# A change to a kernel

A Trainium2 kernel in raw Bass. Each change is traced through the code before it is run; then its result is given, and at the end why.

## The inputs

From the reference program:

~~~python
kernel_name = 'mk_xattn_ffn_d2_seqx_r8_c8d6c7'
~~~

The reference program's inputs, by name, type and shape:

~~~text
x: float32 [8, 256, 128]
ctx_1024: float32 [8, 64, 128]
mask_Bx1x1xS2_ik0: int32 [8, 1, 1, 64]
mask_1x1xSxS2_ik0: int32 [1, 1, 256, 64]
L0_xattn_Wq: float32 [128, 128]
L0_xattn_Wk: float32 [128, 128]
L0_xattn_Wv: float32 [128, 128]
L0_xattn_Wp: float32 [128, 128]
L0_xattn_bp: float32 [128]
L0_ffn_Wg: float32 [128, 16]
L0_ffn_bg: float32 [16]
L0_ffn_bias: float32 [16]
L0_ffn_W1: float32 [16, 128, 256]
L0_ffn_b1: float32 [16, 256]
L0_ffn_W2: float32 [16, 256, 128]
L0_ffn_b2: float32 [16, 128]
L1_xattn_Wq: float32 [128, 128]
L1_xattn_bq: float32 [128]
L1_xattn_Wk: float32 [128, 128]
L1_xattn_bk: float32 [128]
L1_xattn_Wv: float32 [128, 128]
L1_xattn_bv: float32 [128]
L1_ffn_Wg: float32 [128, 8]
L1_ffn_W1: float32 [8, 128, 512]
L1_ffn_b1: float32 [8, 512]
L1_ffn_W2: float32 [8, 512, 128]
L1_ffn_b2: float32 [8, 128]
~~~

## The kernel

This version passes the check below. Parts that the changes do not touch are left out, as marked.

~~~python
from contextlib import ExitStack
import concourse.bass as bass
from concourse import mybir
ALU = mybir.AluOpType
ACT = mybir.ActivationFunctionType
AX = mybir.AxisListType
F32 = mybir.dt.float32
BF16 = mybir.dt.bfloat16
I32 = mybir.dt.int32
U32 = mybir.dt.uint32
P = 128
B, S, D = 8, 256, 128
S2 = 64
H, DH = 16, 8
TOK = B * S
NT = TOK // P
QT = S // P
NC = H // 2
# ... lines 19 to 23 left out
KR = NP * 2 * DH
MASK = 2.0 ** 100
E0N, F0 = 16, 256
UP0 = TOK
REG0 = 2 * TOK + P
PAD0 = E0N * REG0
U = 8
NB0 = 2 * TOK // P + E0N
E1N, F1, CAP = 8, 512, 256
UP1 = 2 * CAP
REG1 = 3 * CAP
ROW = D + 1
# ... lines 36 to 38 left out
def tensors(nc, ctx):
    m = Named()
    def sb(name, shape, dt=F32):
        return ctx.enter_context(nc.sbuf_tensor(name, shape, dt))
    m.ident = sb("ident", [P, P])
    m.identb = sb("identb", [P, P], BF16)
    m.upper = sb("upper", [P, P], BF16)
    m.upperf = sb("upperf", [P, P])
    m.onesb = sb("onesb", [P, P], BF16)
    m.sel = sb("sel", [80, NC, P], BF16)
    m.hmask = sb("hmask", [KR, 2])
    m.iota_e = sb("iota_e", [P, E0N])
# ... lines 51 to 57 stand in the diff
    m.wp = sb("wp", [P, P])
    m.bp = sb("bp", [P, P])
    m.bq = sb("bq", [P, 1])
    m.bk = sb("bk", [P, 1])
    m.bv = sb("bv", [P, P])
    m.wg0 = sb("wg0", [P, E0N])
    m.bg0 = sb("bg0", [P, 2, E0N])
    m.bgs = sb("bgs", [P, E0N])
    m.wg1 = sb("wg1", [P, E1N])
    m.w1_0 = sb("w1_0", [P, E0N * F0])
    m.w2_0 = sb("w2_0", [P, 2, E0N * D])
    m.b1_0 = sb("b1_0", [P, E0N, 2])
    m.b2_0 = sb("b2_0", [P, E0N * D])
    m.b1_1 = sb("b1_1", [P, E1N, 4])
    m.x = sb("x", [P, NT, D])
    m.ctxr = sb("ctxr", [P, 4, P])
    m.ctxT = sb("ctxT", [P, 512])
# ... lines 75 to 77 left out
    m.krep = sb("krep", [KR, NC, B, S2], BF16)
    m.mi = sb("mi", [P, 2, S2], I32)
# ... lines 80 to 85 stand in the diff
    m.st = sb("st", [P, 2, 2, QT, 6])
    m.mv = sb("mv", [P, 2, 2, QT, 2])
# ... lines 88 to 103 left out
    m.pT = sb("pT", [P, NC, S])
# ... lines 105 to 123 left out
    m.wa = sb("wa", [P, NT, E1N])
    m.wb = sb("wb", [P, NT])
# ... lines 126 to 138 stand in the diff
    m.xb = sb("xb", [P, 8, ROW])
    m.xbT = sb("xbT", [P, 2, S])
    m.hb = sb("hb", [P, 2, F0])
    m.hT = sb("hT", [P, 2, 4 * S])
# ... lines 143 to 145 left out
    m.ps = [ctx.enter_context(nc.psum_tensor(f"ps{i}", [P, 512], F32)) for i in range(8)]
    m.w1_1 = m.w1_0[:, :].rearrange("p (e f) -> p e f", e=E1N)
    m.w2_1 = m.w2_0[:, :, :].rearrange("p g (e d) -> p (g e d)", e=E0N).rearrange("p (e g d) -> p e g d", e=E1N, g=4)
# ... lines 149 to 161 stand in the diff
        m = tensors(nc, ctx)
        xs0 = nc.dram_tensor("xs0", [PAD0 + P, ROW], F32).ap()
        xs1 = nc.dram_tensor("xs1", [E1N * REG1, ROW], F32).ap()
        ys = [nc.dram_tensor(f"ys{L}", [2 * TOK, D], F32).ap() for L in (0, 1)]
        PA, PT_, PO, PM, PJ, PG = m.ps[0:2], m.ps[2:4], m.ps[4], m.ps[5], m.ps[6], m.ps[7]
        sem = Named()
        sem.in_q = ctx.enter_context(nc.semaphore("in_q"))
        sem.in_l1 = ctx.enter_context(nc.semaphore("in_l1"))
        sem.in_small = ctx.enter_context(nc.semaphore("in_small"))
        sem.zero_ok = ctx.enter_context(nc.semaphore("zero_ok"))
# ... lines 172 to 180 stand in the diff
        sem.in_ffn = ctx.enter_context(nc.semaphore("in_ffn"))
        sem.in_w1 = ctx.enter_context(nc.semaphore("in_w1"))
        sem.filled = ctx.enter_context(nc.semaphore("filled"))
        sem.v_step = ctx.enter_context(nc.semaphore("v_step"))
        sem.a_step = ctx.enter_context(nc.semaphore("a_step"))
        sem.g_step = ctx.enter_context(nc.semaphore("g_step"))
        sem.ctx_ps = ctx.enter_context(nc.semaphore("ctx_ps"))
        sem.ctx_ok = ctx.enter_context(nc.semaphore("ctx_ok"))
        sem.k_ps = ctx.enter_context(nc.semaphore("k_ps"))
        sem.k_split = ctx.enter_context(nc.semaphore("k_split"))
        sem.krep_in = ctx.enter_context(nc.semaphore("krep_in"))
        sem.kst_ok = ctx.enter_context(nc.semaphore("kst_ok"))
        sem.v_ps = ctx.enter_context(nc.semaphore("v_ps"))
        sem.v_ok = ctx.enter_context(nc.semaphore("v_ok"))
        sem.sub_ps = ctx.enter_context(nc.semaphore("sub_ps"))
        sem.keep_ok = ctx.enter_context(nc.semaphore("keep_ok"))
        sem.live_ps = ctx.enter_context(nc.semaphore("live_ps"))
        sem.live_ok = ctx.enter_context(nc.semaphore("live_ok"))
        sem.var1 = ctx.enter_context(nc.semaphore("var1"))
        sem.guess1 = ctx.enter_context(nc.semaphore("guess1"))
        sem.xn_ok = ctx.enter_context(nc.semaphore("xn_ok"))
        sem.xn_ps = ctx.enter_context(nc.semaphore("xn_ps"))
        sem.xnT_ok = ctx.enter_context(nc.semaphore("xnT_ok"))
        sem.q_ps = ctx.enter_context(nc.semaphore("q_ps"))
        sem.qf_ok = ctx.enter_context(nc.semaphore("qf_ok"))
        sem.qh_ok = ctx.enter_context(nc.semaphore("qh_ok"))
        sem.qr_ok = ctx.enter_context(nc.semaphore("qr_ok"))
        sem.qm_ok = ctx.enter_context(nc.semaphore("qm_ok"))
        sem.ql_ok = ctx.enter_context(nc.semaphore("ql_ok"))
        sem.a_ps = ctx.enter_context(nc.semaphore("a_ps"))
        sem.mx_ok = ctx.enter_context(nc.semaphore("mx_ok"))
        sem.mx_ps = ctx.enter_context(nc.semaphore("mx_ps"))
        sem.rm_ok = ctx.enter_context(nc.semaphore("rm_ok"))
        sem.t_ps = ctx.enter_context(nc.semaphore("t_ps"))
        sem.pT_ok = ctx.enter_context(nc.semaphore("pT_ok"))
        sem.o_ps = ctx.enter_context(nc.semaphore("o_ps"))
        sem.oT_ok = ctx.enter_context(nc.semaphore("oT_ok"))
        sem.on_ps = ctx.enter_context(nc.semaphore("on_ps"))
        sem.att_ok = ctx.enter_context(nc.semaphore("att_ok"))
        sem.at_ps = ctx.enter_context(nc.semaphore("at_ps"))
        sem.attT_ok = ctx.enter_context(nc.semaphore("attT_ok"))
        sem.pj_ps = ctx.enter_context(nc.semaphore("pj_ps"))
        sem.x1_ok = ctx.enter_context(nc.semaphore("x1_ok"))
        sem.var2 = ctx.enter_context(nc.semaphore("var2"))
        sem.guess2 = ctx.enter_context(nc.semaphore("guess2"))
        sem.xl_ok = ctx.enter_context(nc.semaphore("xl_ok"))
        sem.xl2_ok = ctx.enter_context(nc.semaphore("xl2_ok"))
        sem.xl_ps = ctx.enter_context(nc.semaphore("xl_ps"))
        sem.xlT_ok = ctx.enter_context(nc.semaphore("xlT_ok"))
        sem.lg_ps = ctx.enter_context(nc.semaphore("lg_ps"))
        sem.lg_ok = ctx.enter_context(nc.semaphore("lg_ok"))
        sem.oh_ok = ctx.enter_context(nc.semaphore("oh_ok"))
        sem.rank_ps = ctx.enter_context(nc.semaphore("rank_ps"))
        sem.slot_ok = ctx.enter_context(nc.semaphore("slot_ok"))
        sem.cnt_ps = ctx.enter_context(nc.semaphore("cnt_ps"))
        sem.gate_d = ctx.enter_context(nc.semaphore("gate_d"))
        sem.gate_e = ctx.enter_context(nc.semaphore("gate_e"))
        sem.gate_ok = ctx.enter_context(nc.semaphore("gate_ok"))
        sem.table_ok = ctx.enter_context(nc.semaphore("table_ok"))
        sem.pad_ok = ctx.enter_context(nc.semaphore("pad_ok"))
        sem.padded = ctx.enter_context(nc.semaphore("padded"))
        sem.mbc_ok = ctx.enter_context(nc.semaphore("mbc_ok"))
        sem.bx_ps = ctx.enter_context(nc.semaphore("bx_ps"))
        sem.bxT_ok = ctx.enter_context(nc.semaphore("bxT_ok"))
        sem.place_ok = ctx.enter_context(nc.semaphore("place_ok"))
        sem.bh_ps = ctx.enter_context(nc.semaphore("bh_ps"))
        sem.bw_ok = ctx.enter_context(nc.semaphore("bw_ok"))
        sem.bh_ok = ctx.enter_context(nc.semaphore("bh_ok"))
        sem.by_ps = ctx.enter_context(nc.semaphore("by_ps"))
        sem.by_ok = ctx.enter_context(nc.semaphore("by_ok"))
        sem.ex_ps = ctx.enter_context(nc.semaphore("ex_ps"))
        sem.exT_ok = ctx.enter_context(nc.semaphore("exT_ok"))
        sem.eh_ps = ctx.enter_context(nc.semaphore("eh_ps"))
        sem.ehT_ok = ctx.enter_context(nc.semaphore("ehT_ok"))
        sem.ey_ps = ctx.enter_context(nc.semaphore("ey_ps"))
        sem.ey_ok = ctx.enter_context(nc.semaphore("ey_ok"))
        sem.eb_in = ctx.enter_context(nc.semaphore("eb_in"))
        sem.xo_ok = ctx.enter_context(nc.semaphore("xo_ok"))
        sem.stored = ctx.enter_context(nc.semaphore("stored"))
# ... lines 260 to 265 left out
        wq, wk, wv, vb = m.wq, m.wk, m.wv, m.vb
        EN = [E0N, E1N]
        block = ctx.enter_context(nc.Block())
        def wait(eng, which, value):
            if not isinstance(value, int) or value > 0:
                eng.wait_ge(which, value)
        def eight(engine, table, j, top):
# ... lines 273 to 278 stand in the diff
                    if 0 <= i + lead < B:
                        stage(L, i + lead, *more)
        def store(sp, b):
            sp.wait_ge(sem.xo_ok, b + 1)
            sp.dma_start(out.rearrange("b s d -> (b s) d")[b * S:(b + 1) * S, :].rearrange("(t p) d -> p t d", p=P),
# ... lines 284 to 298 stand in the diff
                                 (m.w2_0[:, 0, EE * D:(EE + 2) * D].rearrange("p (e d) -> p e d", e=2), a["L0_ffn_W2"][E, 0:P, :].rearrange("e f d -> f e d")),
                                 (m.w2_0[:, 1, EE * D:(EE + 2) * D].rearrange("p (e d) -> p e d", e=2), a["L0_ffn_W2"][E, P:2 * P, :].rearrange("e f d -> f e d")),
                                 (m.b2_0[:, EE * D:(EE + 2) * D], a["L0_ffn_b2"][E].rearrange("e d -> (e d)").partition_broadcast(P))):
                    sp.dma_start(dst, src).then_inc(sem.in_ffn, 16)
            def fill(L, b):
                if b == 0:
                    sp.wait_ge(sem.in_const, 16 * 8)
                    sp.wait_ge(sem.zero_ok, 1)
                    sp.dma_start(xs0[PAD0:PAD0 + P, :], m.padrow[:, 0:ROW]).then_inc(sem.filled, 16)
                sp.dma_start(xs1[b * REG1 + CAP:b * REG1 + 2 * CAP, :].rearrange("(p r) d -> p (r d)", r=2),
                             m.padrow[:]).then_inc(sem.filled, 16)
# ... lines 310 to 313 left out
            def k_rows(L):
                for i, part in enumerate(K_PART):
                    sp.wait_ge(sem.k_split, 3 * L + part + 1)
                    if i == 0 and L == 1:
                        sp.wait_ge(sem.kst_ok, 1)
                    sp.dma_start(m.krep[16 * i:16 * i + 16, :, :, :].rearrange("r c b k -> r c (b k)"),
# ... lines 320 to 325 stand in the diff
                if n >= 3:
                    sp.wait_ge(sem.t_ps, 4 * (n - 2))
                for i, part in enumerate(Q_PART):
                    sp.wait_ge(ready[part], n + 1)
                    sp.dma_start(m.qst[16 * i:16 * i + 16, n % 3, :, :], src[part][:, n % 2, :]).then_inc(qst_in[n % 3], 16)
            def back_rows(L, b):
                n = B * L + b
                if b == 0:
                    for done in back[L]:
                        sp.wait_ge(done, 16 * (NB0 if L == 0 else 2 * E1N) // len(back[L]))
                if n >= 2:
                    sp.wait_ge(sem.mbc_ok, n - 1)
                for k in range(2):
                    sp.dma_start(m.yl[:, n % 2, k, :, :],
# ... lines 340 to 353 stand in the diff
            sp.wait_ge(sem.padded, 16 * E0N)
            sp.wait_ge(sem.filled, 16 * (1 + E1N + 4))
            def load_block(j, u, wait):
# ... lines 357 to 361 left out
                sp.dma_start(m.xb[:, u, :], xs0[bass.ds(r, P), :]).then_inc(xb_in[u], 16)
# ... lines 363 to 365 left out
            sp.wait_ge(sem.by_ok, NB0)
# ... lines 367 to 377 left out
            for e in range(E1N):
# ... lines 379 to 381 left out
                for h in range(2):
                    sp.dma_start(m.xb[:, 2 * (e % 4) + h, :], xs1[bass.ds(r + h * P, P), :]).then_inc(xb_in[e % 4], 16)
# ... lines 384 to 388 left out
            sp.wait_ge(sem.stored, 16 * B)
# ... lines 390 to 424 stand in the diff
                    pe.wait_ge(read[bank][0], read[bank][1])
            def xn_transpose(L, b):
# ... lines 427 to 430 left out
                for t in range(QT):
                    i = pe.transpose(PM[:, t * P:(t + 1) * P], m.xn[:, n % 2, t, :], m.ident[:])
                i.then_inc(sem.xn_ps, 1)
# ... lines 434 to 440 stand in the diff
                mm(PJ[:, 0:S], wq[L][:], m.xnT[:, n % 2, :]).then_inc(sem.q_ps, 1)
# ... lines 442 to 455 left out
                i.then_inc(sem.a_ps, 1)
# ... lines 457 to 462 stand in the diff
                    i = pe.transpose(PG[:, :].bitcast(BF16)[64:64 + H, S + t * P:S + (t + 1) * P], m.mx[:, n % 2, t, :], m.identb[:])
                i.then_inc(sem.mx_ps, 1)
            def scores_T(L, b, u):
# ... lines 466 to 471 stand in the diff
                    o = PT_[u % 2][:, c * S:(c + 1) * S]
                    mm(o, m.sel[:, 2 * u + c, :], m.rm[:, n % 2, :], start=(c == 0), stop=False, skip_group_check=True)
                    i = mm(o, m.kst[:, b, 2 * u + c, :, :], m.qst[:, n % 3, 2 * u + c, :], start=False, stop=True,
                           skip_group_check=True)
# ... lines 476 to 483 stand in the diff
                for c in range(NC):
# ... lines 485 to 505 left out
                read["PJ"] = (sem.x1_ok, b + 1)
# ... lines 507 to 521 left out
                read["PG"] = (sem.oh_ok, n + 1)
# ... lines 523 to 526 left out
            def ranks(L, b):
# ... lines 528 to 530 left out
                read["PG"] = (sem.slot_ok, n + 1)
# ... lines 532 to 536 left out
                mm(o[1], m.onesb[:], m.s1[:, n % 2, :, 0:EN[L]], start=False, stop=True, skip_group_check=True).then_inc(sem.rank_ps, 1)
            def counts(L):
                pe.wait_ge(sem.slot_ok, B * (L + 1))
                mm(PG[:, 0:2 * EN[L]], m.onesb[:], m.s2[:, (B - 1) % 3, :, 0:EN[L]]).then_inc(sem.cnt_ps, 1)
            def order(L):
                o = [(xn_transpose, 2), (scores_T, 0, 0), (scores_T, 0, 1), (q_product, 2)]
                if L == 0:
                    o += [(att_transpose, -1), (scores, 1, 0), (ranks, -2), (scores_T, 0, 2), (project, -1)]
                else:
# ... lines 546 to 555 stand in the diff
                    pe.wait_ge(xb_in[u], (s - u) * (16 // U) + 16)
                    pe.transpose(m.ps[u % 2][:, 0:P], m.xb[:, u, 0:D], m.ident[:]).then_inc(sem.bx_ps, 1)
# ... lines 558 to 617 left out
        def _(dve):
            done = [0]
            def then(i):
                done[0] += 1
                i.then_inc(sem.v_step, 1)
                dve.wait_ge(sem.v_step, done[0])
            tt, ts, stt, copy = dve.tensor_tensor, dve.tensor_scalar, dve.scalar_tensor_tensor, dve.tensor_copy
            dve.memset(m.onesb[:], 1.0)
# ... lines 626 to 635 stand in the diff
                    dve.wait_ge(sem.t_ps, 4 * B)
# ... lines 637 to 639 left out
            def split_keys(L):
                if L == 1:
                    dve.wait_ge(sem.in_l1, 16 * 6)
                    dve.wait_ge(sem.krep_in, 16 * NP)
                dve.wait_ge(sem.k_ps, L + 1)
                then(ts(m.kf[:], [PA[1], PT_[0]][L][:], m.bk[:, 0:1] if L else 0.0, None, ALU.add))
                copy(m.kh[:], m.kf[:]).then_inc(sem.k_split, 1)
                dve.wait_ge(sem.k_split, 3 * L + 1)
                then(tt(m.kr[:], m.kf[:], m.kh[:], ALU.subtract))
                copy(m.km[:], m.kr[:]).then_inc(sem.k_split, 1)
                dve.wait_ge(sem.k_split, 3 * L + 2)
                tt(m.kl[:], m.kr[:], m.km[:], ALU.subtract).then_inc(sem.k_split, 1)
            def split_values(L):
                if L == 1:
                    dve.wait_ge(sem.in_l1, 16 * 6)
                for g in range(2):
# ... lines 656 to 662 stand in the diff
                        else:
# ... lines 664 to 686 stand in the diff
                    i = dve.bn_stats(st[:, n % 2, t, :], m.x[:, 2 * b + t, :])
# ... lines 688 to 691 left out
                ts(ve[:, n % 2, :], mv[:, n % 2, :, 1], EPS, None, ALU.add).then_inc(ready, 1)
# ... lines 693 to 710 left out
            def statistics1(L, b):
                if L == 0:
# ... lines 713 to 720 stand in the diff
                root(0, n, sem.guess1)
# ... lines 722 to 726 left out
            def q_biased(L, b):
                n = B * L + b
                dve.wait_ge(sem.q_ps, n + 1)
                stt(m.qf[:, n % 2, :], PJ[:, 0:S], m.bq[:, 0:1], m.live[:, b, :], ALU.add, ALU.mult).then_inc(sem.qf_ok, 1)
            def q_rest(L, b):
                n = B * L + b
                dve.wait_ge(sem.qh_ok, n + 1)
                src = m.qf[:, n % 2, :] if L else PJ[:, 0:S]
# ... lines 735 to 757 left out
            def residual(L, b):
                n = B * L + b
                x = m.x[:, 2 * b:2 * b + 2, :]
                if L == 0:
                    dve.wait_ge(sem.pj_ps, b + 1)
                    dve.wait_ge(sem.xp_ok, b + 1)
                    add = PJ[:, 0:S].rearrange("p (t d) -> p t d", t=QT)
                else:
                    dve.wait_ge(sem.att_ok, n + 1)
                    add = m.att[:, n % 2, :, :, :].rearrange("p (t c) h d -> p t (c h d)", t=QT)
# ... lines 768 to 783 left out
            def choose(L, b):
                n, E = B * L + b, EN[L]
                dve.wait_ge(sem.lg_ps, n + 1)
                lg, src = m.lg[:, 2 * b:2 * b + 2, 0:E], PG[:, 0:2 * E].rearrange("p (t e) -> p t e", t=QT)
# ... lines 788 to 799 left out
            def places(L, b):
                n, E = B * L + b, EN[L]
# ... lines 802 to 810 left out
                dst = m.slot[:, 2 * b:2 * b + 2, :]
# ... lines 812 to 817 left out
            def gates(L):
                v0, v1 = m.v8[:, :, 0], m.v8[:, :, 1]
                w0, w1 = m.wt[:, 0, :], m.wt[:, 1, :]
                if L == 1:
                    tt(m.wa[:], m.lg[:, :, 0:E1N], m.v8[:, :, 0:1].broadcast_to([P, NT, E1N]), ALU.subtract)
                tt(m.wd[:], v1, v0, ALU.subtract).then_inc(sem.gate_d, 1)
                dve.wait_ge(sem.gate_e, L + 1)
                if L == 0:
                    then(ts(m.wb[:], m.wc[:], 1.0, None, ALU.add))
                    then(dve.reciprocal(w0, m.wb[:]))
                    then(tt(w1, m.wc[:], w0, ALU.mult))
                else:
                    then(dve.tensor_reduce(m.wb[:], m.wa[:], AX.X, ALU.add))
                    then(dve.reciprocal(m.we[:], m.wb[:]))
                    then(tt(m.wc[:], m.wc[:], m.we[:], ALU.mult))
                    then(stt(m.wb[:], m.we[:], 1e-9, m.wc[:], ALU.add, ALU.add))
                    then(dve.reciprocal(m.wd[:], m.wb[:]))
                    tt(w0, m.we[:], m.wd[:], ALU.mult)
                    then(tt(w1, m.wc[:], m.wd[:], ALU.mult))
# ... lines 837 to 885 stand in the diff
                        expert.extend(eight(mybir.EngineType.DVE, m.blk_e, s, E0N - 1))
                    wait(dve, sem.bh_ps, s - 1)
                    copy(m.w1b[:, u % 2, :], m.w1_0[:, bass.ds(expert[s] * F0, F0)]).then_inc(sem.bw_ok, 1)
                    dve.wait_ge(sem.bx_ps, s + 1)
                    copy(m.place[:, s:s + 1], m.xb[:, u, D:ROW].bitcast(I32)).then_inc(sem.place_ok, 1)
                if first <= 2 <= last:
# ... lines 892 to 895 left out
                    dve.tensor_tensor(m.yb[:, v, :], m.ps[6 + (u - 2) % 2][:, 0:D],
                                      m.b2_0[:, bass.ds(e * D, D)], ALU.add).then_inc(sem.by_ok, 1)
            dve.wait_ge(sem.in_ffn, 16 * 4 * B)
            dve.wait_ge(sem.table_ok, 1)
# ... lines 900 to 908 stand in the diff
                if e >= 4:
# ... lines 910 to 917 left out
        def _(act):
            fn = act.activation
            def copy(o, i):
                return fn(o, i, ACT.Copy)
# ... lines 922 to 966 left out
            def attT(L, b):
                act.wait_ge(sem.at_ps, b + 1)
                wait(act, sem.pj_ps, b - 1)
                copy(m.attT[:, b % 2, :], PM[:, 0:S]).then_inc(sem.attT_ok, 1)
            def xlT(L, b):
# ... lines 972 to 974 left out
                copy(m.xlT[:, n % 2, :], PM[:, 0:S]).then_inc(sem.xlT_ok, 1)
            def order(L):
                return [(xnT, 2), (weights, 0, 0), (weights, 0, 1), (q_high, 2)] + ([(attT, -1)] if L == 0 else []) + [
                    (q_middle, 2), (guess1, 3), (weights, 0, 2), (weights, 0, 3), (guess2, -1), (sums, 0), (xlT, -1), (maxima, 1)]
            def gates(L):
                act.wait_ge(sem.gate_d, L + 1)
                if L == 1:
# ... lines 982 to 1004 stand in the diff
                if first <= 0:
                    act.wait_ge(sem.bx_ps, s + 1)
                    wait(act, sem.bh_ps, s - 1)
                    copy(m.xbT[:, u % 2, 0:P], m.ps[u % 2][:, 0:P]).then_inc(sem.bxT_ok, 1)
# ... lines 1009 to 1039 left out
        def _(pool):
# ... lines 1041 to 1067 left out
            i.then_inc(sem.vb_ok, 1)
            pool.wait_ge(sem.vb_ok, 1)
            pool.memset(m.zero, 0.0).then_inc(sem.zero_ok, 1)
            pool.wait_ge(sem.keep_ok, 1)
            pool.wait_ge(sem.sub_ok, 1)
# ... lines 1073 to 1083 stand in the diff
                pool.wait_ge(sem.xn_ok, b + 1)
                x = m.x[:, 2 * b:2 * b + 2, :]
                pool.tensor_tensor(x, x, m.bp[:].unsqueeze(1).broadcast_to([P, QT, D]), ALU.add).then_inc(sem.xp_ok, 1)
# ... lines 1087 to 1103 left out
def constants():
    import numpy as np
    sel = np.zeros((80, NC, 2, S2), np.float32)
# ... lines 1107 to 1111 left out
    hmask = np.zeros((KR, 2), np.float32)
    for r in range(KR):
        hmask[r, r % 16 // DH] = 1.0
    ids = (p[:, None, None] + P * np.arange(NT)[None, :, None] + TOK * np.arange(2)[None, None, :]).astype(np.int32)
    side = np.zeros((P, 3, QT, 2), np.float32)
# ... lines 1117 to 1120 left out
    pad.view(np.int32)[:, :, D] = SKIP
    return {"c_ident": np.eye(P, dtype=np.float32), "c_upper": np.triu(np.ones((P, P), np.float32), 1),
# ... lines 1123 to 1129 stand in the diff
    from concourse.bass_utils import run_bass_kernel_spmd
    nc = bacc.Bacc("TRN2", target_bir_lowering=False, num_devices=1)
# ... lines 1132 to 1134 left out
    for L in (0, 1):
# ... lines 1136 to 1150 left out
~~~

## The check

Each version is built for the chip and then run in the instruction-level simulator with its race detector on. The run must end, and the outputs must be finite and agree with the reference within bounds. A version can fail by a data race, a semaphore race, a deadlock, NaN or inf, wrong values, a read of memory that it has not written, or a refusal by the build. The simulator fills memory that was never written with NaN and refuses most reads of bytes that still belong to an earlier tile.

## Change 1, to the kernel above

~~~diff
--- before.py
+++ after.py
@@ -51,7 +51,7 @@
     m.ids = sb("ids", [P, NT, 2], I32)
     m.side = sb("side", [P, 3, QT, 2])
     m.padrow = sb("padrow", [P, 2 * ROW])
-    m.grid = sb("grid", [1, NB0, E0N])
+    m.number = sb("number", [P, 1])
     m.wq, m.wk, m.wv = ([sb(f"{w}{L}", [P, P]) for L in (0, 1)] for w in ("wq", "wk", "wv"))
     m.vb = [sb(f"vb{L}", [P, B, NC, 32]) for L in (0, 1)]
     m.kst = sb("kst", [KR, B, NC, 2, S2], BF16)
@@ -80,6 +80,7 @@
     m.mf = sb("mf", [P, 2, S2])
     m.pi = sb("pi", [S2, B], I32)
     m.pf = sb("pf", [S2, B])
+    m.keep = sb("keep", [S2, B, S], BF16)
     m.subT = sb("subT", [S2, S])
     m.live = sb("live", [P, B, S], BF16)
     m.mb = sb("mb", [S2, B, S], BF16)
@@ -126,13 +127,13 @@
     m.wc = sb("wc", [P, NT])
     m.wd = sb("wd", [P, NT])
     m.we = sb("we", [P, NT])
-    m.cnt = sb("cnt", [1, 2, E0N])
-    m.tb = sb("tb", [1, 8, E0N])
-    m.be = sb("be", [1, NB0])
-    m.br = sb("br", [1, NB0])
-    m.bs = sb("bs", [1, NB0])
-    m.tot = sb("tot", [1, E0N], I32)
-    m.toi = sb("toi", [1, E0N], I32)
+    m.cnt = sb("cnt", [P, 2, E0N])
+    m.tb = sb("tb", [P, 10, E0N])
+    m.be = sb("be", [P, 2])
+    m.br = sb("br", [P, 2])
+    m.bs = sb("bs", [P, 2])
+    m.tot = sb("tot", [P, E0N], I32)
+    m.toi = sb("toi", [P, E0N], I32)
     m.blk_e = sb("blk_e", [1, NB0], I32)
     m.blk_r = sb("blk_r", [1, NB0], I32)
     m.pad_r = sb("pad_r", [1, E0N], I32)
@@ -149,13 +150,10 @@
     m.b2_1 = m.b2_0[:, 0:E1N * D]
     m.yl = m.hT[:, 0, :].rearrange("p (n k t d) -> p n k t d", n=2, k=2, t=QT)
     m.zero = m.hT[:, 0, :]
-    m.keep = m.hT[0:S2, 1, :].bitcast(BF16).rearrange("p (b q) -> p b q", b=B)
     m.kf = m.xbT[:, :, :].rearrange("p n q -> p (n q)")
     m.kr = m.hb[:, :, :].rearrange("p n q -> p (n q)")
     m.self32 = m.pT[0:80, 0:4, :].rearrange("p c q -> p (c q)")
     m.ctxD = m.pT[:, 4:8, :].rearrange("p c q -> p (c q)").rearrange("p (b k) -> p b k", b=B)
-    m.tc = m.pT[0:1, 0:3, :].rearrange("p c q -> p (c q)").rearrange("p (j e) -> p j e", e=E0N)
-    m.td = m.pT[0:1, 3:6, :].rearrange("p c q -> p (c q)").rearrange("p (j e) -> p j e", e=E0N)
     return m
 def mixture_kernel(nc, a, out):
     with ExitStack() as ctx:
@@ -172,9 +170,12 @@
         sem.vb_ok = ctx.enter_context(nc.semaphore("vb_ok"))
         sem.sub_ok = ctx.enter_context(nc.semaphore("sub_ok"))
         sem.xp_ok = ctx.enter_context(nc.semaphore("xp_ok"))
-        sem.mb_ok = ctx.enter_context(nc.semaphore("mb_ok"))
         sem.v0_ok = ctx.enter_context(nc.semaphore("v0_ok"))
-        sem.mb0_ok = ctx.enter_context(nc.semaphore("mb0_ok"))
+        sem.row_ok = ctx.enter_context(nc.semaphore("row_ok"))
+        sem.row_ps = ctx.enter_context(nc.semaphore("row_ps"))
+        sem.sel_ok = ctx.enter_context(nc.semaphore("sel_ok"))
+        sem.ctxD_ok = ctx.enter_context(nc.semaphore("ctxD_ok"))
+        sem.in_place = ctx.enter_context(nc.semaphore("in_place"))
         sem.in_const = ctx.enter_context(nc.semaphore("in_const"))
         sem.in_ctx = ctx.enter_context(nc.semaphore("in_ctx"))
         sem.in_mask = ctx.enter_context(nc.semaphore("in_mask"))
@@ -273,6 +274,9 @@
             return nc.values_load_multi_w_load_instructions(
                 table[0:1, j:j + 8], engines=[engine], min_val=0, max_val=top,
                 skip_runtime_bounds_check_because="table() bounds them")[1]
+        def pads(eng, engine, e):
+            for r in eight(engine, m.pad_r, e, PAD0):
+                eng.dma_start(xs0[bass.ds(r, P), :], m.padrow[:, 0:ROW]).then_inc(sem.padded, 16)
         def steps(L, order, first=-3, end=B + 2):
             for i in range(first, end):
                 for stage, lead, *more in order:
@@ -284,15 +288,16 @@
                          m.x[:, 2 * b:2 * b + 2, :]).then_inc(sem.stored, 16)
         @block.sync
         def _(sp):
-            for dst, src in ((m.ident[:], a["c_ident"]),
-                             (m.ctxr[:], a["ctx_1024"].rearrange("b k d -> (b k) d").rearrange("(t p) d -> p t d", p=P)),
-                             (wk[0][:], a["L0_xattn_Wk"]), (wv[0][:], a["L0_xattn_Wv"])):
-                sp.dma_start(dst, src).then_inc(sem.in_ctx, 16)
             def load_x(g):
                 sp.dma_start(m.x[:, 4 * g:4 * g + 4, :], a["x"].rearrange("b s d -> (b s) d")[2 * g * S:2 * (g + 1) * S, :]
                              .rearrange("(t p) d -> p t d", p=P)).then_inc(in_x[g], 16)
+            for dst, src in ((m.ident[:], a["c_ident"]),
+                             (m.ctxr[:], a["ctx_1024"].rearrange("b k d -> (b k) d").rearrange("(t p) d -> p t d", p=P)),
+                             (wk[0][:], a["L0_xattn_Wk"])):
+                sp.dma_start(dst, src).then_inc(sem.in_ctx, 16)
             load_x(0)
             sp.dma_start(wq[0][:], a["L0_xattn_Wq"]).then_inc(sem.in_q, 16)
+            sp.dma_start(wv[0][:], a["L0_xattn_Wv"]).then_inc(sem.in_q, 16)
             def ffn_weights(L, b):
                 E, EE = slice(2 * b, 2 * b + 2), 2 * b
                 for dst, src in ((m.w1_0[:, EE * F0:(EE + 2) * F0].rearrange("p (e f) -> p e f", e=2), a["L0_ffn_W1"][E].rearrange("e d f -> d e f")),
@@ -320,6 +325,9 @@
                                  [m.kh, m.km, m.kl][part][:, :]).then_inc(sem.krep_in, 16)
             k_rows(0)
             load_x(1)
+            for dst, src in ((m.ids[:], a["c_ids"]), (m.side[:], a["c_side"]), (m.padrow[:], a["c_pad"]),
+                             (m.iota_e[:], a["c_iota"]), (m.number[:], a["c_number"])):
+                sp.dma_start(dst, src).then_inc(sem.in_place, 16)
             def q_rows(L, b):
                 n = B * L + b
                 src, ready = [m.qh, m.qm, m.ql], [sem.qh_ok, sem.qm_ok, sem.ql_ok]
@@ -340,14 +348,21 @@
                                  ys[L][k * TOK + b * S:k * TOK + (b + 1) * S, :].rearrange("(t p) d -> p t d", p=P)
                                  ).then_inc(yl_in[n % 2], 16)
             steps(0, [(q_rows, 2)], end=-1)
+            for dst, src in ((wk[1][:], a["L1_xattn_Wk"]), (wv[1][:], a["L1_xattn_Wv"]), (m.bk[:], a["L1_xattn_bk"]),
+                             (m.bv[:], a["L1_xattn_bv"].partition_broadcast(P)), (m.bq[:], a["L1_xattn_bq"]), (wq[1][:], a["L1_xattn_Wq"])):
+                sp.dma_start(dst, src).then_inc(sem.in_l1, 16)
+            for dst, src in ((m.bp[:], a["L0_xattn_bp"].partition_broadcast(P)), (m.wp[:], a["L0_xattn_Wp"]),
+                             (m.wg0[:], a["L0_ffn_Wg"]), (m.bg0[:, 0, :], a["L0_ffn_bg"].partition_broadcast(P)),
+                             (m.bg0[:, 1, :], a["L0_ffn_bias"].partition_broadcast(P)), (m.wg1[:], a["L1_ffn_Wg"]),
+                             (m.b1_1[:], a["c_b1T"]), (m.b1_0[:], a["c_b1T0"])):
+                sp.dma_start(dst, src).then_inc(sem.in_small, 16)
+            load_x(2)
+            steps(0, [(q_rows, 2)], first=-1, end=0)
             k_rows(1)
-            load_x(2)
             load_x(3)
-            steps(0, [(q_rows, 2), (ffn_weights, 0), (fill, 0)], first=-1)
+            steps(0, [(q_rows, 2), (ffn_weights, 0), (fill, 0)], first=0)
             sp.wait_ge(sem.pad_ok, 1)
-            for e in range(E0N):
-                r = sp.value_load(m.pad_r[0:1, e:e + 1], min_val=0, max_val=PAD0)
-                sp.dma_start(xs0[bass.ds(r, P), :], m.padrow[:, 0:ROW]).then_inc(sem.padded, 16)
+            pads(sp, mybir.EngineType.SP, 0)
             sp.wait_ge(sem.table_ok, 1)
             for done in sent[0]:
                 sp.wait_ge(done, 16 * NT)
@@ -390,35 +405,36 @@
         @block.tensor
         def _(pe):
             mm = pe.matmul
-            pe.wait_ge(sem.in_ctx, 16 * 4)
+            pe.wait_ge(sem.in_ctx, 16 * 3)
             for t in range(4):
                 i = pe.transpose(PA[0][:, t * P:(t + 1) * P], m.ctxr[:, t, :], m.ident[:])
             i.then_inc(sem.ctx_ps, 1)
             pe.wait_ge(sem.ctx_ok, 1)
             mm(PA[1][:, :], wk[0][:], m.ctxT[:]).then_inc(sem.k_ps, 1)
-            for L in (0, 1):
-                if L == 1:
-                    pe.wait_ge(sem.in_l1, 16 * 6)
-                for g in range(2):
-                    if L == 1:
-                        pe.wait_ge(sem.v_ok, g + 1)
-                    for b in range(4):
-                        i = mm(PT_[g][:, b * P:(b + 1) * P], m.ctxD[:, 4 * g + b, :], wv[L][:])
-                    i.then_inc(sem.v_ps, 1)
+            for g in range(2):
+                for b in range(4):
+                    i = mm(PT_[g][:, b * P:(b + 1) * P], m.ctxD[:, 4 * g + b, :], wv[0][:])
+                i.then_inc(sem.v_ps, 1)
             pe.wait_ge(sem.keep_ok, 1)
             for t in range(2):
                 i = pe.transpose(PG[0:S2, t * P:(t + 1) * P], m.mf[:, t, :], m.ident[:])
             i.then_inc(sem.sub_ps, 1)
-            def masks_and_keys():
-                pe.wait_ge(sem.k_split, 1)
+            def second_keys():
+                pe.wait_ge(sem.in_l1, 16 * 6)
+                pe.wait_ge(sem.v_ok, 2)
+                mm(PT_[0][:, :], wk[1][:], m.ctxT[:]).then_inc(sem.k_ps, 1)
+                for g in range(2):
+                    for b in range(4):
+                        i = mm([PT_[1], PO][g][:, b * P:(b + 1) * P], m.ctxD[:, 4 * g + b, :], wv[1][:])
+                    i.then_inc(sem.v_ps, 1)
+            def live_keys():
                 pe.wait_ge(sem.keep_ok, 2)
-                pe.wait_ge(sem.qr_ok, 1)
                 for g in range(4):
-                    mm([PA[0], PA[1], PO, PJ][g][:], m.onesb[0:S2, :], m.keep[:, 2 * g:2 * g + 2, :]).then_inc(sem.live_ps, 1)
-                pe.wait_ge(sem.v_ok, 4)
-                mm(PT_[0][:, :], wk[1][:], m.ctxT[:]).then_inc(sem.k_ps, 1)
-                pe.wait_ge(sem.live_ok, 4)
-                pe.wait_ge(sem.k_split, 4)
+                    mm([PA[0], PA[1], PT_[0], PT_[1]][g][:], m.onesb[0:S2, :], m.keep[:, 2 * g:2 * g + 2, :]).then_inc(sem.live_ps, 1)
+            def block_rows():
+                pe.wait_ge(sem.row_ok, 1)
+                mm(PG[0:1, 0:NB0], m.be[0:NB0, 0:1], m.ident[0:NB0, 0:NB0])
+                mm(PG[0:1, NB0:2 * NB0], m.br[0:NB0, 1:2], m.ident[0:NB0, 0:NB0]).then_inc(sem.row_ps, 1)
             read = {"PM": None, "PJ": None, "PG": (sem.sub_ok, 1)}
             def after_read(bank):
                 if read[bank]:
@@ -434,7 +450,7 @@
             def q_product(L, b):
                 n = B * L + b
                 if n == 0:
-                    pe.wait_ge(sem.in_q, 16)
+                    pe.wait_ge(sem.in_q, 32)
                 pe.wait_ge(sem.xnT_ok, n + 1)
                 after_read("PJ")
                 read["PJ"] = (sem.qr_ok, n + 1)
@@ -457,6 +473,7 @@
             def max_transpose(L, b):
                 n = B * L + b
                 pe.wait_ge(sem.mx_ok, 4 * n + 4)
+                pe.wait_ge(sem.sel_ok, 1)
                 after_read("PG")
                 read["PG"] = (sem.rm_ok, n + 1)
                 for t in range(QT):
@@ -466,6 +483,11 @@
                 n = B * L + b
                 if u == 0:
                     pe.wait_ge(sem.rm_ok, n + 1)
+                if n == 0 and u < 2:
+                    if u == 0:
+                        pe.wait_ge(sem.k_split, 4)
+                    else:
+                        pe.wait_ge(sem.v_ok, 3)
                 if 4 * n + u >= 2:
                     pe.wait_ge(sem.pT_ok, 4 * n + u - 1)
                 for c in range(2):
@@ -476,8 +498,8 @@
                 i.then_inc(sem.t_ps, 1)
             def values(L, b):
                 n = B * L + b
-                if n == 0 or n == B:
-                    pe.wait_ge(sem.v_ok, 2 * L + 2)
+                if n == 0:
+                    pe.wait_ge(sem.v_ok, 4)
                 pe.wait_ge(sem.pT_ok, 4 * n + 4)
                 if n >= 1:
                     pe.wait_ge(sem.att_ok, n)
@@ -546,10 +568,13 @@
                     o += [(scores, 1, 0), (ranks, -2), (scores_T, 0, 2)]
                 return o + [(scores, 1, 1), (scores_T, 0, 3), (scores, 1, 2), (scores, 1, 3), (values, 0),
                             (xl_transpose, -1), (max_transpose, 1), (o_transpose, 0), (router, -1)]
-            steps(0, order(0), end=-1)
-            masks_and_keys()
-            steps(0, order(0), first=-1)
+            steps(0, order(0), end=0)
+            second_keys()
+            steps(0, order(0), first=0)
             counts(0)
+            live_keys()
+            block_rows()
+            pe.wait_ge(sem.live_ok, 4)
             def block_step(s, u, first=0, last=2):
                 if first <= 0:
                     wait(pe, sem.bxT_ok, s - 1)
@@ -626,10 +651,7 @@
             dve.memset(m.rm[:], 0.0)
             dve.memset(m.s2[:], 0.0)
             dve.wait_ge(sem.ctx_ps, 1)
-            copy(m.ctxT[:], PA[0][:])
-            for h in range(2):
-                i = copy(m.ctxD.rearrange("p b (h k) -> p b h k", h=2)[:, :, h, :], PA[0][:].rearrange("p (b k) -> p b k", b=B))
-            i.then_inc(sem.ctx_ok, 1)
+            copy(m.ctxT[:], PA[0][:]).then_inc(sem.ctx_ok, 1)
             def keys(L):
                 dve.wait_ge(sem.krep_in, 16 * NP * (L + 1))
                 if L == 1:
@@ -656,7 +678,7 @@
                     dve.wait_ge(sem.v_ps, 2 * L + g + 1)
                     for h in range(2):
                         rows = slice(64 * h, 64 * h + 64)
-                        src = PT_[g][rows, :].rearrange("p (b c h d) -> p b c h d", b=4, c=NC, h=2)[:, :, :, h, :]
+                        src = [PT_[0], PT_[1], PT_[1], PO][2 * L + g][rows, :].rearrange("p (b c h d) -> p b c h d", b=4, c=NC, h=2)[:, :, :, h, :]
                         dst = vb[L][rows, 4 * g:4 * g + 4, :, 8 * h:8 * h + 8]
                         if L == 0:
                             i = copy(dst, src)
@@ -664,23 +686,11 @@
                             bv = m.bv[rows, :].rearrange("p (c h d) -> p c h d", c=NC, h=2)[:, :, h, :]
                             i = tt(dst, src, bv.unsqueeze(1).broadcast_to([64, 4, NC, DH]), ALU.add)
                     i.then_inc(sem.v_ok, 1)
-            def constants_and_live():
-                dve.wait_ge(sem.in_const, 16 * 8)
-                copy(m.identb[:], m.ident[:])
-                copy(m.upper[:], m.upperf[:])
+            def live_queries():
                 for g in range(4):
                     dve.wait_ge(sem.live_ps, g + 1)
-                    ts(m.live[:, 2 * g:2 * g + 2, :], [PA[0], PA[1], PO, PJ][g][:].rearrange("p (b q) -> p b q", b=2), 1.0, None,
+                    ts(m.live[:, 2 * g:2 * g + 2, :], [PA[0], PA[1], PT_[0], PT_[1]][g][:].rearrange("p (b q) -> p b q", b=2), 1.0, None,
                        ALU.min).then_inc(sem.live_ok, 1)
-            split_keys(0)
-            dve.wait_ge(sem.vb_ok, 1)
-            split_values(0)
-            dve.wait_ge(sem.in_mask, 32)
-            ts(m.pf[:], m.pi[:], 0.0, None, ALU.not_equal)
-            ts(m.mf[:], m.mi[:], 0.0, None, ALU.not_equal).then_inc(sem.keep_ok, 1)
-            dve.wait_ge(sem.in_const, 16 * 8)
-            copy(m.sel[:].rearrange("p c k -> p (c k)"), m.self32[:])
-            split_values(1)
             def statistics(v, n, b, ready):
                 st, mv, ve = m.st[:, v], m.mv[:, v], m.ve[:, v]
                 for t in range(QT):
@@ -713,8 +723,6 @@
                     dve.wait_ge(in_x[b // 2], 16)
                 if L == 1:
                     combine(0, b)
-                    if b == 0:
-                        dve.wait_ge(sem.mb_ok, 1)
                 statistics(0, B * L + b, b, sem.var1)
             def normal1(L, b):
                 n = B * L + b
@@ -837,49 +845,61 @@
             def table(L):
                 dve.wait_ge(sem.cnt_ps, L + 1)
                 E = EN[L]
-                then(copy(m.cnt[0:1, :, 0:E], PG[0:1, 0:2 * E].rearrange("p (k e) -> p k e", k=2)))
-                c0, c1, ie = m.cnt[0:1, 0, 0:E], m.cnt[0:1, 1, 0:E], m.iota_e[0:1, 0:E]
-                r = [m.tb[0:1, i, 0:E] for i in range(8)]
+                R = slice(0, NB0)
+                then(copy(m.cnt[R, :, 0:E], PG[R, 0:2 * E].rearrange("p (k e) -> p k e", k=2)))
+                c0, c1, ie = m.cnt[R, 0, 0:E], m.cnt[R, 1, 0:E], m.iota_e[R, 0:E]
+                r = [m.tb[R, i, 0:E] for i in range(10)]
                 if L == 1:
-                    then(ts(r[0], c0, float(CAP), float(CAP), ALU.min, ALU.add))
-                    stt(m.blk_r[0:1, 0:E], ie, float(REG1), r[0], ALU.mult, ALU.add).then_inc(sem.table_ok, 1)
+                    then(ts(r[0][0:1], c0[0:1], float(CAP), float(CAP), ALU.min, ALU.add))
+                    stt(m.blk_r[0:1, 0:E], ie[0:1], float(REG1), r[0][0:1], ALU.mult, ALU.add).then_inc(sem.table_ok, 1)
                     return
                 then(ts(r[0], c0, float(UP0), None, ALU.add))
-                stt(m.pad_r[0:1, :], ie, float(REG0), r[0], ALU.mult, ALU.add).then_inc(sem.pad_ok, 1)
-                then(stt(m.toi[:], c0, float(P - 1), c1, ALU.add, ALU.add))
-                then(ts(m.tot[:], m.toi[:], 7, None, ALU.logical_shift_right))
-                then(copy(r[1], m.tot[:]))
-                then(dve.memset(r[2], 1.0))
+                stt(m.pad_r[0:1, :], ie[0:1], float(REG0), r[0][0:1], ALU.mult, ALU.add).then_inc(sem.pad_ok, 1)
+                dve.memset(r[2], 1.0)
+                then(stt(m.toi[R, :], c0, float(P - 1), c1, ALU.add, ALU.add))
+                stt(r[5], ie, float(REG0), c1, ALU.mult, ALU.subtract)
+                then(ts(m.tot[R, :], m.toi[R, :], 7, None, ALU.logical_shift_right))
+                then(copy(r[1], m.tot[R, :]))
                 then(dve.tensor_tensor_scan(r[3], r[2], r[1], 0.0, ALU.mult, ALU.add))
+                ts(r[7], r[3], m.number[R, 0:1], None, ALU.is_le)
                 then(tt(r[4], r[3], r[1], ALU.subtract))
-                then(stt(r[5], ie, float(REG0), c1, ALU.mult, ALU.subtract))
+                dve.tensor_reduce(m.be[R, 0:1], r[7], AX.X, ALU.add)
                 then(stt(r[6], r[4], float(-P), r[5], ALU.mult, ALU.add))
-                over = [1, NB0, E0N]
-                then(tt(m.tc[:], r[3].unsqueeze(1).broadcast_to(over), m.grid[:], ALU.is_le))
-                then(dve.tensor_reduce(m.be[:], m.tc[:], AX.X, ALU.add))
-                then(tt(m.tc[:], m.be[:].unsqueeze(2).broadcast_to(over), ie.unsqueeze(1).broadcast_to(over), ALU.is_equal))
-                then(tt(m.td[:], m.tc[:], r[6].unsqueeze(1).broadcast_to(over), ALU.mult))
-                then(dve.tensor_reduce(m.br[:], m.td[:], AX.X, ALU.add))
-                then(stt(m.bs[:], m.grid[:, :, 0], float(P), m.br[:], ALU.mult, ALU.add))
-                then(ts(m.br[:], m.be[:], float(E0N), 1e8, ALU.is_ge, ALU.mult))
-                then(stt(m.bs[:], m.bs[:], float(UP0), m.br[:], ALU.add, ALU.add))
-                then(ts(m.blk_r[:, 0:NB0], m.bs[:], float(PAD0), None, ALU.min))
-                ts(m.blk_e[:, 0:NB0], m.be[:], float(E0N - 1), None, ALU.min).then_inc(sem.table_ok, 1)
+                ts(m.br[R, 0:1], m.be[R, 0:1], float(E0N), 1e8, ALU.is_ge, ALU.mult)
+                then(stt(r[8], ie, m.be[R, 0:1], r[6], ALU.is_equal, ALU.mult))
+                then(dve.tensor_reduce(m.bs[R, 0:1], r[8], AX.X, ALU.add))
+                then(stt(m.bs[R, 1:2], m.number[R, :], float(P), m.bs[R, 0:1], ALU.mult, ALU.add))
+                stt(m.br[R, 1:2], m.bs[R, 1:2], float(UP0), m.br[R, 0:1], ALU.add, ALU.add).then_inc(sem.row_ok, 1)
+                dve.wait_ge(sem.row_ps, 1)
+                ts(m.blk_r[:, 0:NB0], PG[0:1, NB0:2 * NB0], float(PAD0), None, ALU.min)
+                ts(m.blk_e[:, 0:NB0], PG[0:1, 0:NB0], float(E0N - 1), None, ALU.min).then_inc(sem.table_ok, 1)
             def order(L):
                 return [(normalise, -1), (statistics1, 3), (choose, -2)] + ([(q_biased, 2)] if L == 1 else []) + [
                     (q_rest, 2), (maximum, 1, 0), (q_low, 2), (residual, -1), (maximum, 1, 1), (places, -2), (maximum, 1, 2),
                     (normal2, -1), (maximum, 1, 3), (normal1, 3)]
+            dve.wait_ge(sem.in_mask, 32)
+            ts(m.pf[:], m.pi[:], 0.0, None, ALU.not_equal)
+            ts(m.mf[:], m.mi[:], 0.0, None, ALU.not_equal).then_inc(sem.keep_ok, 1)
+            split_keys(0)
             steps(0, order(0), end=-1)
-            constants_and_live()
+            dve.wait_ge(sem.vb_ok, 1)
+            split_values(0)
+            dve.wait_ge(sem.in_const, 16 * 3)
             keys(0)
+            copy(m.identb[:], m.ident[:])
+            copy(m.upper[:], m.upperf[:])
+            copy(m.sel[:].rearrange("p c k -> p (c k)"), m.self32[:]).then_inc(sem.sel_ok, 1)
+            steps(0, order(0), first=-1, end=0)
             split_keys(1)
+            split_values(1)
             dve.wait_ge(sem.in_small, 16 * 8)
             tt(m.bgs[:], m.bg0[:, 0, :], m.bg0[:, 1, :], ALU.add)
-            steps(0, order(0), first=-1)
-            gates(0)
+            steps(0, order(0), first=0)
             table(0)
             dve.memset(m.s2[:, 2, :, :], 0.0)
             keys(1)
+            gates(0)
+            live_queries()
             def block_step(s, u, first=0, last=2):
                 if first <= 0:
                     if s % 8 == 0:
@@ -900,9 +920,11 @@
             expert = []
             for s in range(NB0 + 2):
                 block_step(s, s % U, first=max(0, s - NB0 + 1), last=s)
+            dve.wait_ge(sem.live_ok, 4)
+            then(stt(m.mb[:], m.keep[:], 1.0, m.live[0:S2, :, :], ALU.subtract, ALU.mult))
             steps(1, order(1))
+            table(1)
             gates(1)
-            table(1)
             dve.wait_ge(sem.in_w1, 16 * (2 * E1N + 1))
             for e in range(E1N):
                 dve.wait_ge(sem.ey_ps, e + 1)
@@ -982,23 +1004,20 @@
                     fn(m.wa[:], m.wa[:], ACT.Exp)
                 fn(m.wc[:], m.wd[:], ACT.Exp).then_inc(sem.gate_e, 1)
             act.preload_act_table_set("natural_log_exp_and_others")
-            for dst, src in ((m.upperf[:], a["c_upper"]), (m.self32[:], a["c_sel"]), (m.hmask[:], a["c_hmask"]),
-                             (m.iota_e[:], a["c_iota"]), (m.ids[:], a["c_ids"]), (m.side[:], a["c_side"]),
-                             (m.padrow[:], a["c_pad"]), (m.grid[:], a["c_grid"])):
+            for dst, src in ((m.self32[:], a["c_sel"]), (m.hmask[:], a["c_hmask"]), (m.upperf[:], a["c_upper"])):
                 act.dma_start(dst, src).then_inc(sem.in_const, 16)
             act.dma_start(m.mi[:], a["mask_1x1xSxS2_ik0"].rearrange("a b q k -> (a b q) k").rearrange("(t p) k -> p t k", p=P)).then_inc(sem.in_mask, 16)
             act.dma_start(m.pi[:], a["mask_Bx1x1xS2_ik0"]).then_inc(sem.in_mask, 16)
-            for dst, src in ((wv[1][:], a["L1_xattn_Wv"]), (wk[1][:], a["L1_xattn_Wk"]), (wq[1][:], a["L1_xattn_Wq"]),
-                             (m.bk[:], a["L1_xattn_bk"]), (m.bq[:], a["L1_xattn_bq"]),
-                             (m.bv[:], a["L1_xattn_bv"].partition_broadcast(P))):
-                act.dma_start(dst, src).then_inc(sem.in_l1, 16)
-            for dst, src in ((m.wp[:], a["L0_xattn_Wp"]), (m.bp[:], a["L0_xattn_bp"].partition_broadcast(P)),
-                             (m.wg0[:], a["L0_ffn_Wg"]), (m.bg0[:, 0, :], a["L0_ffn_bg"].partition_broadcast(P)),
-                             (m.bg0[:, 1, :], a["L0_ffn_bias"].partition_broadcast(P)), (m.wg1[:], a["L1_ffn_Wg"]),
-                             (m.b1_1[:], a["c_b1T"]), (m.b1_0[:], a["c_b1T0"])):
-                act.dma_start(dst, src).then_inc(sem.in_small, 16)
+            act.wait_ge(sem.ctx_ok, 1)
+            for h in range(2):
+                i = copy(m.ctxD.rearrange("p b (h k) -> p b h k", h=2)[:, :, h, :], m.ctxT[:].rearrange("p (b k) -> p b k", b=B))
+            i.then_inc(sem.ctxD_ok, 1)
             act.wait_ge(sem.sub_ps, 1)
             copy(m.subT[:], PG[0:S2, 0:S]).then_inc(sem.sub_ok, 1)
+            steps(0, order(0))
+            act.wait_ge(sem.pad_ok, 1)
+            pads(act, mybir.EngineType.Activation, 8)
+            gates(0)
             steps(0, order(0))
             gates(0)
             def block_step(s, u, first=0, last=1):
@@ -1073,11 +1092,6 @@
             for b in range(B):
                 i = pool.tensor_scalar(m.keep[:, b, :], m.subT[:], m.pf[:, b:b + 1], None, ALU.mult)
             i.then_inc(sem.keep_ok, 1)
-            pool.wait_ge(sem.live_ok, 4)
-            pool.wait_ge(sem.keep_ok, 2)
-            pool.tensor_scalar(m.keep[:], m.keep[:], -1.0, None, ALU.add).then_inc(sem.mb0_ok, 1)
-            pool.wait_ge(sem.mb0_ok, 1)
-            pool.tensor_tensor(m.mb[:], m.keep[:], m.live[0:S2, :, :], ALU.mult).then_inc(sem.mb_ok, 1)
             pool.wait_ge(sem.in_const, 16 * 8)
             pool.wait_ge(sem.in_small, 16 * 8)
             def add_bias(b):
@@ -1123,7 +1137,7 @@
             "c_sel": sel.reshape(80, NC * P), "c_hmask": hmask,
             "c_iota": np.tile(np.arange(E0N, dtype=np.float32), (P, 1)), "c_ids": ids, "c_side": side,
             "c_pad": pad.reshape(P, 2 * ROW),
-            "c_grid": np.tile(np.arange(NB0, dtype=np.float32)[:, None], (1, 1, E0N)).reshape(1, NB0, E0N)}
+            "c_number": p.astype(np.float32).reshape(P, 1)}
 def kernel(**inputs):
     import numpy as np
     import concourse.bacc as bacc
~~~

### Trace

1. The hunks in order.
- Tensors: `grid` goes, `number` [P,1] comes; `keep` gets its own [64, 8, 256] bf16 buffer; `cnt`, `tb`, `be`, `br`, `bs`, `tot`, `toi` span P partitions; `tc`, `td` and the `keep` alias in `hT` go.
- Semaphores: `mb_ok`, `mb0_ok` go; `row_ok`, `row_ps`, `sel_ok`, `ctxD_ok`, `in_place` come.
- Helper: `pads` loads eight offsets and issues eight pad stores.
- SP: `wv[0]` moves from `in_ctx` to `in_q`; five constants go on `in_place`; the `in_l1` and `in_small` loads move to SP; the pad stores are halved.
- PE: `in_ctx` wait 48; layer-1 values move to `second_keys` with banks PT_[1], PO; `live_keys`, `block_rows` are new; `in_q` wait 32; waits in `max_transpose`, `scores_T`, `values`.
- DVE: the `ctxD` copy goes; the start is reordered; `table(0)` works on 48 partitions; `mb` is computed here.
- ACT: three `in_const` loads; the `ctxD` copy; a `steps`, `pads`, `gates` group.
- Pool: the `mb` computation goes. Host: `c_number` replaces `c_grid`.

2. Space. `keep` adds 4096 bytes per partition, `grid` frees 48*16*4 = 3072, `tb` adds 128, and `be`, `br`, `bs` free 3*(192-8) = 552. `number` adds a few bytes. Growth is about 0.6 KiB, so no sum is needed.

3. The start on PE. `pe.wait_ge(sem.in_ctx, 16 * 3)` covers ident, ctxr and `wk[0]`, the three DMAs left in that loop. Four transposes go to PA[0], then `pe.wait_ge(sem.ctx_ok, 1)`, then the key product from `ctxT`. DVE now does `copy(m.ctxT[:], PA[0][:]).then_inc(sem.ctx_ok, 1)`, so `ctxT` is ordered.

4. Next on PE is `mm(PT_[g][:, ...], m.ctxD[:, 4 * g + b, :], wv[0][:])`, g=0, b=0. Who writes `ctxD`, and what orders it? The DVE copy before `ctx_ok` is removed. ACT writes it: `act.wait_ge(sem.ctx_ok, 1)`, two copies, `i.then_inc(sem.ctxD_ok, 1)`. Both PE and ACT are released by the same `ctx_ok` value 1. Between PE's `ctx_ok` wait and this matmul the printed hunk is complete and holds only the key product. No printed line waits on `ctxD_ok`. The ACT write of `pT[:, 4:8, :]` and the PE read are unordered.

5. Does something else close it indirectly? PE would need a wait fed by ACT after the copies. ACT's next increment is `sub_ok`, behind `sub_ps`, which PE raises only after the value products. Nothing closes it. All eight matmuls (g=0,1; b=0..3) are exposed.

6. The second operand, `wv[0]`. Its DMA now does `then_inc(sem.in_q, 16)`. The first `in_q` wait on PE is in `q_product` with `pe.wait_ge(sem.in_q, 32)`, later in PE's queue than the value products. It is issued after `in_ctx`'s three DMAs, and the Trainium skill's DMA page says that completion is not FIFO per issuing engine and that only the full semaphore count shows the data landed. So this read is unordered with the DMA write as well.

7. What do these reads see? The key product streams 512 fp32 columns, while ACT copies 2*256 values per partition-half pattern with its own issue cost, and the `wv[0]` DMA was issued early. The data may have arrived by timing, in which case values are right and only the ordering is missing. If not, the bytes are unwritten NaN. The missing order holds on every schedule; the unwritten read is only possible.

8. Constants. ACT issues upper, sel and hmask on `in_const`: 3*16 = 48. The other five moved to `in_place`. DVE's wait is now `16 * 3`. But `fill` at b=0 on SP still has `sp.wait_ge(sem.in_const, 16 * 8)`, and Pool still has `pool.wait_ge(sem.in_const, 16 * 8)` before `add_bias`. Neither line is in the diff's changes. No printed line adds to `in_const` beyond 48, and the eight former loads made exactly 128. Both waits stall for ever.

9. Effect of that stall: Pool never reaches `xp_ok`, and DVE's `residual` waits `xp_ok`, b+1 = 1. SP never leaves `fill(0, 0)`. The run would hang in layer 0, well after the value products of step 4, which stand before any normalised query is used.

10. ACT's tail. New lines are `steps(0, order(0))`, the `pad_ok` wait, `pads`, `gates(0)`; then the kept context repeats `steps(0, order(0))` and `gates(0)`. Layer 0 is traced twice on ACT. The second pass would repeat increments such as `attT_ok` and `xlT_ok` out of count with its peers. It lies beyond the stall of step 9, so it is not met first.

11. `keep` and `mb`. Pool writes `keep`, raising `keep_ok` to 2. `live_keys` waits `keep_ok` 2. DVE's four `live_ok` increments precede the wait for 4 ahead of the `mb` formula, and `then` waits after it. This part is ordered.

12. Bank reuse in `second_keys`. It waits `v_ok` 2, so PT_[0] and PT_[1] have been read out. Layer-1 keys go to PT_[0], values to PT_[1] and PO, matching `split_values`' list [PT_[0], PT_[1], PT_[1], PO]. First `scores_T` at u=0 waits `k_split` 4, raised after `kf` is taken from PT_[0]; u=1 waits `v_ok` 3, after PT_[1] is read. `values` waits `v_ok` 4 for PO. These counts agree.

13. `table(0)`. The transposing products take K=48, M=1, N=48 in fp32, output columns 0:48 and 48:96 of PG. The second product's start flag clears bits, not data, per the Trainium skill's PSUM page, and neither accumulates later. `number` is loaded on `in_place`, which no printed line waits on; the DVE read of `m.number[R, 0:1]` has no printed direct order to its DMA. It is a further possible race, later than step 4.

14. Weighing. Three classes exist: unordered `ctxD` and `wv[0]` reads at the very start of PE's stream, the certain stall on `in_const`, and the doubled ACT pass. The race is met first in time and exists on every schedule; a hang would be the report only if the detector missed it. The unwritten read depends on timing. The forecast is a data race between ACT's (or the DMA's) write and PE's first value product.

Verdict before the run: it fails with a data race (chance of passing: 2 in 100).

### Result

The version failed with a data race.

~~~text
RaceCondition: Single-core race (core 0)
READ(wv0) without proper synchronization with prior op WRITE(wv0) that updates in_q to 32, but this READ only waited on in_q >= 0. The prior op is SDMA packets on HWDGE queue of SP (qSPDynamicHW) engines 0,1,2,3,4,5,6,7,8,9,10,11,12,13,14,15 (#5 on engine 0).
Prior Instruction I-57 :  SP DMACopy out=[dt.float32@wv0_set:[[128, 128], [1, 128]]] in=[dt.float32@in_L0_xattn_Wv_set:[[128, 128], [1, 128]]] queue=qSPDynamicHW mode=Copy oob_is_err=True cce_op=AluOpType.bypass single_packet=False ant_dge_precooked=True  update:S[in_q]+=16
Current Instruction I-1079 :  PE Matmult out=[dt.float32@ps2_set:[[512, 128], [1, 128]]] in=[dt.float32@wv0_set:[[128, 128], [1, 128]], dt.float32@pT_set+1024:[[2048, 128], [1, 128]]] start_tensor_calc=True stop_tensor_calc=True tile_size=(128, 128) tile_position=(0, 0) 
~~~

## Trying a fix

Step 6 found it: I-1079 is a value product reading `wv0`; I-57 is SP's load, raising `in_q` to 32, against a wait of 0. PE needs `in_q` 32 there, and `ctxD_ok` (step 4). Steps 8, 10 and 13 name further slips, mended too.

~~~diff
--- before.py
+++ after.py
@@ -308,5 +308,5 @@
             def fill(L, b):
                 if b == 0:
-                    sp.wait_ge(sem.in_const, 16 * 8)
+                    sp.wait_ge(sem.in_place, 16 * 5)
                     sp.wait_ge(sem.zero_ok, 1)
                     sp.dma_start(xs0[PAD0:PAD0 + P, :], m.padrow[:, 0:ROW]).then_inc(sem.filled, 16)
@@ -412,4 +412,6 @@
             pe.wait_ge(sem.ctx_ok, 1)
             mm(PA[1][:, :], wk[0][:], m.ctxT[:]).then_inc(sem.k_ps, 1)
+            pe.wait_ge(sem.in_q, 32)
+            pe.wait_ge(sem.ctxD_ok, 1)
             for g in range(2):
                 for b in range(4):
@@ -894,4 +896,5 @@
             split_values(1)
             dve.wait_ge(sem.in_small, 16 * 8)
+            dve.wait_ge(sem.in_place, 16 * 5)
             tt(m.bgs[:], m.bg0[:, 0, :], m.bg0[:, 1, :], ALU.add)
             steps(0, order(0), first=0)
@@ -1018,6 +1021,4 @@
             act.wait_ge(sem.pad_ok, 1)
             pads(act, mybir.EngineType.Activation, 8)
-            gates(0)
-            steps(0, order(0))
             gates(0)
             def block_step(s, u, first=0, last=1):
@@ -1093,5 +1094,6 @@
                 i = pool.tensor_scalar(m.keep[:, b, :], m.subT[:], m.pf[:, b:b + 1], None, ALU.mult)
             i.then_inc(sem.keep_ok, 1)
-            pool.wait_ge(sem.in_const, 16 * 8)
+            pool.wait_ge(sem.in_const, 16 * 3)
+            pool.wait_ge(sem.in_place, 16 * 5)
             pool.wait_ge(sem.in_small, 16 * 8)
             def add_bias(b):
~~~

Both value operands are now awaited at their full counts. SP, Pool and DVE await the five `in_place` loads, 80, before using constants; `pad_ok` carries that order to ACT's pad stores. ACT runs layer 0 once, with pads before gates, as DVE does. The loads and the `ctxD` copies depend on no later PE work, so no cycle is visible. The main risk is a left-out line that still relies on the old semaphore grouping or bank order. Chance of passing: 77 in 100.

The patched version passed the check.

The run confirms that the five edits together pass; none was tested alone, and the patched version was not run on a chip. The patch cures the fault: PE waits for both operands at full counts. All that the change set out to do stays; the second ACT pass over layer 0, which goes, was a slip (step 10). After Pool's waits on `in_const` at 48 and on `in_place` at 80, the printed Pool lines read only `x` and `bp`, so whether Pool needs these two waits rests on left-out lines.

## Why change 1 failed

The rule comes from the message and the Trainium skill's DMA page: only a DMA's full count shows that its data landed, and completion is not FIFO per issuing engine. Before the change, PE's wait for `in_ctx` at `16 * 4` counted `wv[0]`, and `ctx_ok` followed DVE's own `ctxD` copies. The stall has its own rule: a wait passes only if the increments left on its semaphore reach its count. On a chip too, nothing would hold the matmul until the weights land; whether it would lose that race was not run.

The trace in hindsight. The forecast made before the first run was right. Step 6 decided it, naming `wv[0]` and `in_q`; step 4 found the `ctxD` race beside it.

Two steps are false in part. Step 7 says "ACT copies 2*256 values": each copy moves 8*64 = 512 values per partition, so 2*512. Step 8 says "The other five moved to `in_place`": four moved (ids, side, padrow, iota_e), `number` is new and `grid` is gone.

The first result settles only the `wv[0]` race. The `in_const` stall of step 8 (128 awaited, 48 supplied) stands in the code and was never run by itself. The patched version waits on `in_place` at `16 * 5` in SP's `fill` and on Pool, drops the repeated ACT pass of step 10, and adds the DVE wait on `in_place` ahead of `table(0)` that step 13 found missing. Its pass fits those steps without proving each one.

To carry over. When a load moves to another semaphore or a copy moves to another engine, find the first reader of each buffer on every engine that reads it and check that it is ordered, directly or through other waits, after the new semaphore's full count; then recount every remaining wait on the old semaphore against the increments still left.
